# A change to a kernel

A Trainium2 kernel in Tile for eight cores. Each change is traced through the code before it is run; then its result is given, and at the end why.

## The inputs

From the reference program:

~~~python
kernel_name = 'mk_metaformer_d1_conv_nchw96_r2_35d614'
~~~

The reference program's inputs, by name, type and shape, before any split over the cores:

~~~text
x: bfloat16 [4, 48, 128, 128]
L0_conv_w_pc: bfloat16 [12, 12, 3, 3]
L0_conv_w_in: bfloat16 [254, 48, 1, 1]
L0_conv_fft_w: bfloat16 [254, 1, 1, 8, 5]
L0_conv_w_out: bfloat16 [48, 127, 1, 1]
L0_ffn_W1: bfloat16 [192, 48]
L0_ffn_b1: bfloat16 [192]
L0_ffn_W2: bfloat16 [48, 192]
L0_ffn_b2: bfloat16 [48]
~~~

## The kernel

This version passes the check below.

~~~python
import numpy as np
import concourse.bass as bass
from concourse import mybir
from concourse.libnrt import PhysicalAddress, logical_to_physical_core_id
from concourse.replica_groups import get_dma_mask_from_physical
ACT = mybir.ActivationFunctionType
ALU = mybir.AluOpType
AX = mybir.AxisListType
F32, F16, BF16, U16 = mybir.dt.float32, mybir.dt.float16, mybir.dt.bfloat16, mybir.dt.uint16
NODE = 128
MAGIC = float(2**31)
GS = 16.0
def input_shard_spec():
    return {"x": (("core_a", "core_b"), None, None, None)}
def _basis():
    n = np.arange(8)
    B, idx, seen = [], [], set()
    for k1 in range(8):
        for k2 in range(8):
            if (k1, k2) in seen:
                continue
            m = ((-k1) % 8, (-k2) % 8)
            seen |= {(k1, k2), m}
            ph = 2 * np.pi * (k1 * n[:, None] + k2 * n[None, :]) / 8
            kk = (k1, k2) if k2 <= 4 else m
            c, s = np.cos(ph).ravel(), np.sin(ph).ravel()
            B.append(c / np.linalg.norm(c))
            idx.append(kk)
            if m != (k1, k2):
                B.append(s / np.linalg.norm(s))
                idx.append(kk)
    return np.array(B), idx
def _constants():
    B, idx = _basis()
    F = np.zeros((8, 2, 8, 2, 64))
    for p in range(2):
        F[:, p, :, p, :] = B.T.reshape(8, 8, 64)
    F = F.reshape(128, 128)
    G = F.T * GS
    sel = np.zeros((128, 128))
    for f, (a, b) in enumerate(idx):
        for p in range(2):
            if b in (0, 4):
                sel[a * 5 + b, p * 64 + f] += 0.5 / GS
                sel[((-a) % 8) * 5 + b, p * 64 + f] += 0.5 / GS
            else:
                sel[a * 5 + b, p * 64 + f] += 1.0 / GS
    C = 48 * np.eye(48) - 1
    Cm = np.zeros((128, 96))
    Cm[0:48, 0:48] = C
    Cm[64:112, 48:96] = C
    msk = np.zeros((128, 8))
    ex = np.zeros((128, 128))
    for e in range(2):
        for k in range(48):
            msk[e * 64 + k, e * 4 + k // 12] = 1
            ex[k % 12, e * 64 + k] = 1
    return np.concatenate([Cm, np.eye(128), ex, msk, F, G, sel], axis=1).astype(np.float16)
def kernel(tc, ins, outs):
    nc = tc.nc
    x, out = ins["x"], outs[0]
    V, S, P, T = nc.vector, nc.scalar, nc.gpsimd, nc.tensor
    cdata = _constants()
    cdram = nc.inline_tensor(cdata, name="kconst")
    mk = np.zeros((2, 128, 2), np.float32)
    mk[1, 112:, 0] = 1.0
    mk[0, :16, 1] = 1.0
    mdram = nc.inline_tensor(mk, name="kmask")
    zdram = nc.inline_tensor(np.zeros((16, 2048), np.float32), name="kzero")
    with (
        tc.sbuf_pool(name="persist", bufs=1) as pp,
        tc.sbuf_pool(name="work", bufs=2) as wp,
        tc.psum_pool(name="ps", bufs=1) as ps,
    ):
        def bank(tag="m"):
            return ps.tile([128, 512], F32, name=tag, tag=tag, bufs={"z": 2, "ab": 3, "d": 1, "m": 2}[tag])
        def after(later, earlier):
            tc.add_manual_dep(later.ins, earlier.ins.name,
                              mybir.DependencyInfo(mybir.DependencyClass.NoSync, mybir.DependencyReason.DATA),
                              reason="accumulation groups of one bank in turn")
        pid = nc.sync.partition_id()
        half = nc.sync.snap(pid % 2)
        xr = pp.tile([128, 4, 8, 8, 16], BF16, name="xr")
        xs = pp.tile([128, 4, 8, 8, 16], BF16, name="xs")
        xh = pp.tile([48, 8, 8, 16], BF16, name="xh")
        masks = pp.tile([128, 2], F32, name="masks")
        cs = pp.tile([128, cdata.shape[1]], F16, name="cs")
        V.memset(xh[:], 0.0)
        NC1 = 96 + 128 + 128 + 8
        nc.scalar.dma_start(out=cs[:, 0:NC1], in_=cdram[:, 0:NC1])
        for p in (48, 112):
            nc.scalar.dma_start(out=xr[p:p + 16].rearrange("p q r w c -> p (q r w c)").bitcast(F32), in_=zdram[:, :])
        xv = x[0, :, bass.ds(half * 64, 64), :].rearrange("c (q s r) w -> c q s (r w)", q=4, s=2)
        for q0, q1 in ((0, 1), (1, 2), (2, 4)):
            for s in range(2):
                nc.sync.dma_start(out=xr[s * 64:s * 64 + 48, q0:q1].rearrange("p q r w c -> p q (r w c)"),
                                  in_=xv[:, q0:q1, s])
        for r in (0, 7):
            nc.sync.dma_start(out=xh[:, :, r, :],
                              in_=x[0, :, bass.ds(64 - half, 1), :].rearrange("c r (w k) -> c (r w) k", k=16))
        nc.sync.dma_start(out=masks[:], in_=mdram[bass.ds(half, 1), :, :].rearrange("o p k -> (o p) k"))
        Cm, I, Ex, Msk = cs[:, 0:96], cs[:, 96:224], cs[:, 224:352], cs[:, 352:360]
        Fm, Gm, Sel = cs[:, 360:488], cs[:, 488:616], cs[:, 616:744]
        wi = pp.tile([128, 2, 48], BF16, name="wi")
        fw = pp.tile([128, 2, 40], BF16, name="fw")
        wo = pp.tile([48, 128], BF16, name="wo")
        w1a = pp.tile([128, 48], BF16, name="w1a")
        w1c = pp.tile([64, 48], BF16, name="w1c")
        w2 = pp.tile([48, 192], BF16, name="w2")
        wpc = pp.tile([12, 12, 9], BF16, name="wpc")
        b1r = pp.tile([1, 192], BF16, name="b1r")
        b2r = pp.tile([1, 48], BF16, name="b2r")
        P.memset(wo[:, 96:128], 0.0)
        w_in, fft, w_out = ins["L0_conv_w_in"], ins["L0_conv_fft_w"], ins["L0_conv_w_out"]
        W1, b1, W2, b2 = ins["L0_ffn_W1"], ins["L0_ffn_b1"], ins["L0_ffn_W2"], ins["L0_ffn_b2"]
        w_in2 = w_in[:, :, :, :].rearrange("o c a b -> o (c a b)")
        fft2 = fft[:, :, :, :, :].rearrange("o a b r c -> o (a b r c)")
        nc.scalar.dma_start(out=wpc[:], in_=ins["L0_conv_w_pc"][:, :, :, :].rearrange("o i a b -> o i (a b)"))
        nc.scalar.dma_start(out=cs[:, NC1:], in_=cdram[:, NC1:])
        for h in range(2):
            nc.gpsimd.dma_start(out=wi[:, h, :], in_=w_in2[126 * h:126 * h + 128, :])
            nc.gpsimd.dma_start(out=fw[:, h, :], in_=fft2[126 * h:126 * h + 128, :])
        nc.scalar.dma_start(out=wo[:, 0:127], in_=w_out[:, :, :, :].rearrange("o c a b -> o (c a b)"))
        nc.scalar.dma_start(out=w1a[:], in_=W1[0:128, :])
        nc.scalar.dma_start(out=w1c[:], in_=W1[128:192, :])
        nc.scalar.dma_start(out=w2[:], in_=W2[:, :])
        nc.scalar.dma_start(out=b1r[:], in_=b1[:].rearrange("(o p) -> o p", o=1))
        nc.scalar.dma_start(out=b2r[:], in_=b2[:].rearrange("(o p) -> o p", o=1))
        def quant(dst, src):
            V.tensor_scalar(out=dst.bitcast(U16), in0=src.bitcast(U16), scalar1=MAGIC, scalar2=MAGIC,
                            op0=ALU.add, op1=ALU.subtract)
        xt = pp.tile([128, 4, 8, 2, 64], F16, name="xt")
        xt12 = pp.tile([128, 960], F16, name="xt12")
        P.memset(xt[:, :, :, :, 48:64], 0.0)
        x12 = xt12[:].rearrange("p (w g c) -> p w g c", w=8, g=10)
        ss = pp.tile([128, 80], F32, name="ss1")
        rst = pp.tile([128, 80], F32, name="rst1")
        neghalf = pp.tile([128, 16], F32, name="neghalf")
        eps1 = pp.tile([128, 1], F32, name="eps1")
        dummy = pp.tile([128, 2], F32, name="dummy")
        V.memset(eps1[:], 2304.0e-6)
        V.memset(neghalf[:], -0.5)
        S.activation(out=dummy[:, 0:1], in_=eps1[:], func=ACT.Sqrt)
        def rstd1(k):
            S.activation(out=rst[:, k], in_=ss[:, k], func=ACT.Sqrt, bias=eps1[:], scale=1.0 / 48)
            V.reciprocal(out=rst[:, k], in_=rst[:, k])
        def ln1(q):
            V.tensor_copy(out=xs[:, q].rearrange("p w r c -> p r w c"), in_=xr[:, q])
            dps = []
            for w0 in (0, 4):
                dp = bank()
                dps.append(dp)
                for j in range(4):
                    T.matmul(dp[:, j * 96:(j + 1) * 96], lhsT=xs[:, q, w0 + j].rearrange("p r c -> p (r c)"), rhs=Cm,
                             start=True, stop=True)
                k0 = q * 16 + w0 * 2
                sq = wp.tile([128, 384], F32, name="sq", bufs=4)
                S.activation(out=sq[:], in_=dp[:, 0:384], func=ACT.Square)
                V.tensor_reduce(out=ss[:, k0:k0 + 8], in_=sq[:].rearrange("p (k c) -> p k c", c=48), axis=AX.X, op=ALU.add)
            rstd1(slice(q * 16, q * 16 + 16))
            for w0, dp in zip((0, 4), dps):
                k0 = q * 16 + w0 * 2
                d4 = dp[:, 0:384].rearrange("p (w s c) -> p w s c", w=4, s=2)
                r4 = rst[:, k0:k0 + 8].rearrange("p (w s) -> p w s", s=2).unsqueeze(3)
                V.tensor_tensor(out=x12[:, w0:w0 + 4, 1 + 2 * q:3 + 2 * q, :], in0=d4[:, :, :, 0:12],
                                in1=r4.to_broadcast([128, 4, 2, 12]), op=ALU.mult)
                V.tensor_tensor(out=xt[:, q, w0:w0 + 4, :, 12:48], in0=d4[:, :, :, 12:48],
                                in1=r4.to_broadcast([128, 4, 2, 36]), op=ALU.mult)
        def ln1_halo():
            xhp = bank()
            for w in range(8):
                T.matmul(xhp[:, w * 48:(w + 1) * 48], lhsT=xh[:, w].rearrange("p r c -> p (r c)"), rhs=Cm[0:48, 0:48],
                         start=True, stop=True)
            sq = wp.tile([128, 384], F32, name="sq", bufs=4)
            S.activation(out=sq[:], in_=xhp[:, 0:384], func=ACT.Square)
            V.tensor_reduce(out=ss[:, 64:72], in_=sq[:].rearrange("p (w c) -> p w c", w=8), axis=AX.X, op=ALU.add)
            rstd1(slice(64, 72))
            for e in range(2):
                rm = pp.tile([128, 8], F32, name=f"rm{e}")
                V.tensor_scalar(out=rm[:], in0=rst[:, 64:72], scalar1=masks[:, e:e + 1], scalar2=None, op0=ALU.mult)
                V.tensor_tensor(out=x12[:, :, 9 * e, :],
                                in0=xhp[:, 0:384].rearrange("p (w c) -> p w c", w=8)[:, :, 0:12],
                                in1=rm[:].unsqueeze(2).to_broadcast([128, 8, 12]), op=ALU.mult)
        wblk = pp.tile([128, 9, 2, 64], F16, name="wblk")
        P.memset(wblk[:], 0.0)
        w12 = pp.tile([12, 9, 12], F16, name="w12")
        def conv_weights():
            wa = bank()
            for t in range(9):
                T.matmul(wa[0:12, t * 12:(t + 1) * 12], lhsT=wpc[:, :, t], rhs=I[0:12, 0:12], start=True, stop=True)
            V.tensor_copy(out=w12[:].rearrange("p t o -> p (t o)"), in_=wa[0:12, 0:108])
            wb = bank()
            T.matmul(wb[:, 0:108], lhsT=Ex[0:12, :], rhs=w12[:].rearrange("p t o -> p (t o)"), start=True, stop=True)
            for e in range(2):
                V.tensor_tensor(
                    out=wblk[:, :, e, 0:48].rearrange("p t (g o) -> p t g o", g=4),
                    in0=wb[:, 0:108].rearrange("p (t o) -> p t o", o=12).unsqueeze(2).to_broadcast([128, 9, 4, 12]),
                    in1=Msk[:, e * 4:e * 4 + 4].unsqueeze(1).unsqueeze(3).to_broadcast([128, 9, 4, 12]), op=ALU.mult)
        XPs, cvs = [], []
        for h in range(2):
            XPs.append(pp.tile([128, 6, 130], F16, name=f"XP{h}"))
            cvs.append(pp.tile([128, 8, 64], F16, name=f"cv{h}"))
            P.memset(XPs[h][:], 0.0)
        def conv(h):
            XP, cv = XPs[h], cvs[h]
            for w0 in (0, 4):
                tp = bank()
                prev = None
                for j in range(4):
                    b = (w0 + j) * 120 + (1 + 4 * h) * 12
                    for e in range(2):
                        rows = slice(e * 64, e * 64 + 48)
                        c0 = j * 96
                        own = (16, 96, 0, 80) if e == 0 else (0, 80, 48, 128)
                        halo = (0, 16, -12, 112, 128) if e == 0 else (80, 96, 12, 0, 16)
                        m = T.matmul(tp[rows, c0 + own[0]:c0 + own[1]], lhsT=xt12[:, b:b + 48],
                                     rhs=I[:, own[2]:own[3]], start=True, stop=True)
                        T.matmul(tp[rows, c0 + halo[0]:c0 + halo[1]], lhsT=xt12[:, b + halo[2]:b + halo[2] + 48],
                                 rhs=I[:, halo[3]:halo[4]], start=True, stop=True)
                for e in range(2):
                    rows = slice(e * 64, e * 64 + 48)
                    S.copy(out=XP[rows, :, 1 + w0 * 16:65 + w0 * 16].rearrange("p r (w c) -> p w r c", c=16),
                           in_=tp[rows, 0:384].rearrange("p (w r c) -> p w r c", w=4, r=6))
            cp = bank()
            for t in range(9):
                dy, dx = t // 3, t % 3
                T.matmul(cp[:], lhsT=wblk[:, t].rearrange("p e c -> p (e c)"),
                         rhs=XP[:, dy:dy + 4, dx:dx + 128], start=t == 0, stop=t == 8)
            S.copy(out=cv[:].rearrange("p w (r c) -> p r w c", r=4),
                   in_=cp[:].rearrange("p (r w c) -> p r w c", r=4, w=8))
            tb = bank()
            for w in range(8):
                for e in range(2):
                    T.matmul(tb[e * 64:e * 64 + 64, w * 48:w * 48 + 48], lhsT=cv[:, w], rhs=I[:, e * 64:e * 64 + 48],
                             start=True, stop=True)
            for k in range(2):
                S.copy(out=xt[:, 2 * h + k, :, :, 0:12],
                       in_=tb[:, 0:384].rearrange("p (w k s c) -> p k w s c", w=8, k=2, s=2)[:, k])
        WinT = pp.tile([128, 2, 2, 128], F16, name="WinT")
        fwT = pp.tile([40, 2, 128], F16, name="fwT")
        Wf = pp.tile([128, 256], F32, name="Wf")
        woT = pp.tile([128, 2, 128], F16, name="woT")
        cwT = pp.tile([128, 48], F16, name="cwT")
        w1r = pp.tile([128, 3, 128], F16, name="w1r")
        W1T = pp.tile([128, 3, 128], F16, name="W1T")
        w2r = pp.tile([128, 3, 128], F16, name="w2r")
        W2T = pp.tile([128, 3, 128], F16, name="W2T")
        bq = pp.tile([128, 3], F32, name="bq")
        b16 = pp.tile([128, 3], F16, name="b16")
        for t in (WinT, woT, w1r, w2r, fwT, b16):
            P.memset(t[:], 0.0)
        def weights_a():
            wps = bank()
            for d in range(2):
                r = slice(d * 64, d * 64 + 48)
                for h in range(2):
                    T.matmul(wps[r, h * 128:h * 128 + 127], lhsT=wi[:, h, :], rhs=I[:, h:h + 127], start=True, stop=True)
                V.tensor_copy(out=WinT[r, d, :, 0:127],
                              in_=wps[r, 0:256].rearrange("p (h c) -> p h c", h=2)[:, :, 0:127])
            fps = bank()
            for h in range(2):
                T.matmul(fps[0:40, h * 128:h * 128 + 127], lhsT=fw[:, h, :], rhs=I[:, h:h + 127], start=True, stop=True)
            V.tensor_copy(out=fwT[:, :, 0:127], in_=fps[0:40, 0:256].rearrange("p (h c) -> p h c", h=2)[:, :, 0:127])
            fps2 = bank()
            T.matmul(fps2[:, 0:256], lhsT=Sel[0:40, :], rhs=fwT[:].rearrange("p h c -> p (h c)"), start=True, stop=True)
            V.tensor_copy(out=Wf[:], in_=fps2[:, 0:256])
        def weights_b():
            wps = bank()
            T.matmul(wps[:, 0:48], lhsT=wo[:, :], rhs=I[0:48, 0:48], start=True, stop=True)
            T.matmul(wps[:, 64:112], lhsT=wo[:, :], rhs=Cm[0:48, 0:48], start=True, stop=True)
            S.mul(out=woT[:, 0, 0:48], in_=wps[:, 0:48], mul=GS)
            S.mul(out=woT[:, 1, 64:112], in_=wps[:, 0:48], mul=GS)
            S.mul(out=cwT[:], in_=wps[:, 64:112], mul=GS)
            w1p, w2p, bp = bank(), bank(), bank()
            T.matmul(w2p[:, 0:48], lhsT=w2[:, 0:128], rhs=I[0:48, 0:48], start=True, stop=True)
            T.matmul(bp[:, 0:1], lhsT=b1r[:, 0:128], rhs=I[0:1, 0:1], start=True, stop=True)
            for d in range(2):
                r, rf = slice(d * 64, d * 64 + 48), slice(d * 64, d * 64 + 64)
                T.matmul(w1p[r, 0:128], lhsT=w1a[:], rhs=I, start=True, stop=True)
                T.matmul(w1p[r, 128:192], lhsT=w1c[:], rhs=I[0:64, 0:64], start=True, stop=True)
                S.copy(out=w1r[r, d, :], in_=w1p[r, 0:128])
                S.copy(out=w1r[r, 2, d * 64:d * 64 + 64], in_=w1p[r, 128:192])
                T.matmul(w2p[rf, 64:112], lhsT=w2[:, 128:192], rhs=I[0:48, 0:48], start=True, stop=True)
                S.copy(out=w2r[:, d, d * 64:d * 64 + 48], in_=w2p[:, 0:48])
                S.copy(out=w2r[rf, 2, d * 64:d * 64 + 48], in_=w2p[rf, 64:112])
                T.matmul(bp[rf, 1:2], lhsT=b1r[:, 128:192], rhs=I[0:1, 0:1], start=True, stop=True)
                T.matmul(bp[r, 2:3], lhsT=b2r[:, :], rhs=I[0:1, 0:1], start=True, stop=True)
                S.copy(out=b16[r, 2:3], in_=bp[r, 2:3])
            S.copy(out=b16[:, 0:2], in_=bp[:, 0:2])
            quant(W1T[:], w1r[:])
            quant(W2T[:], w2r[:])
            quant(b16[:], b16[:])
            V.tensor_copy(out=bq[:], in_=b16[:])
        tqs = []
        for k in range(3):
            tqs.append(pp.tile([128, 4, 2, 64], F16, name=f"tq{k}"))
            P.memset(tqs[k][:, :, :, 48:64], 0.0)
        XF, zf, g, dps, rs2, tT, h16, hq, yb, obs = {}, {}, {}, {}, {}, {}, {}, {}, {}, {}
        xsf = xs[:].rearrange("p q w r c -> p (q w) (r c)")
        xtf = xt[:].rearrange("p q w s c -> p (q w) (s c)")
        def dft(u):
            fp = bank()
            for j in range(4):
                T.matmul(fp[:, j * 128:(j + 1) * 128], lhsT=xtf[:, u * 4 + j], rhs=Fm, start=True, stop=True)
            XF[u] = wp.tile([128, 4, 128], F16, name="XF")
            S.copy(out=XF[u][:].rearrange("p w f -> p (w f)"), in_=fp[:])
            zf[u] = wp.tile([128, 4, 2, 256], F16, name="zf")
            g[u] = wp.tile([128, 2, 4, 128], F16, name="g", bufs=4)
        def spec(u, j):
            zp = bank("z")
            T.matmul(zp[:], lhsT=XF[u][:, j, :], rhs=WinT[:].rearrange("p s h c -> p (s h c)"), start=True, stop=True)
            V.tensor_tensor(out=zf[u][:, j], in0=zp[:].rearrange("p (s c) -> p s c", s=2),
                            in1=Wf[:].unsqueeze(1).to_broadcast([128, 2, 256]), op=ALU.mult)
        def gate(u, s):
            ap_, bp_ = bank("ab"), bank("ab")
            for k, t in ((0, ap_), (1, bp_)):
                for j in range(4):
                    T.matmul(t[:, j * 128:(j + 1) * 128], lhsT=zf[u][:, j, s, k * 128:k * 128 + 128], rhs=Gm,
                             start=True, stop=True)
            ga = wp.tile([128, 512], F16, name="ga")
            S.activation(out=ga[:], in_=ap_[:], func=ACT.Gelu)
            V.scalar_tensor_tensor(out=g[u][:, s].rearrange("p w k -> p (w k)"), in0=bp_[:],
                                   scalar=1.0 / GS, in1=ga[:], op0=ALU.mult, op1=ALU.mult)
        def ln2_stats(u):
            dp = dps[u] = bank("d")
            prev = None
            for j in range(4):
                for s in range(2):
                    c0 = j * 96 + s * 48
                    m0 = T.matmul(dp[:, c0:c0 + 48], lhsT=xsf[:, u * 4 + j], rhs=Cm[:, s * 48:s * 48 + 48],
                                  start=True, stop=False)
                    m1 = T.matmul(dp[:, c0:c0 + 48], lhsT=g[u][:, s, j], rhs=cwT[:], start=False, stop=True)
                    if prev is not None:
                        after(m0, prev)
                    prev = m1
            sq2 = wp.tile([128, 384], F32, name="sq2")
            ss2 = wp.tile([128, 8], F32, name="ss2")
            rs2[u] = wp.tile([128, 8], F32, name="rs2")
            S.activation(out=sq2[:], in_=dp[:, 0:384], func=ACT.Square)
            V.tensor_reduce(out=ss2[:], in_=sq2[:].rearrange("p (k c) -> p k c", c=48), axis=AX.X, op=ALU.add)
            P.tensor_scalar(out=rs2[u][:], in0=ss2[:], scalar1=1.0 / 48, scalar2=2304.0e-5, op0=ALU.mult, op1=ALU.add)
            P.tensor_tensor(out=rs2[u][:], in0=rs2[u][:], in1=neghalf[:, 0:8], op=ALU.pow)
        def ln2_norm(u):
            tn = wp.tile([128, 4, 2, 48], F16, name="tn")
            V.tensor_tensor(out=tn[:], in0=dps[u][:, 0:384].rearrange("p (w s c) -> p w s c", w=4, s=2),
                            in1=rs2[u][:].rearrange("p (w s) -> p w s", s=2).unsqueeze(3).to_broadcast([128, 4, 2, 48]),
                            op=ALU.mult)
            quant(tqs[u % 3][:, :, :, 0:48], tn[:])
        def ffn_in(u):
            tp = bank()
            for j in range(4):
                T.matmul(tp[:, j * 128:(j + 1) * 128], lhsT=tqs[u % 3][:, j].rearrange("p s c -> p (s c)"), rhs=I,
                         start=True, stop=True)
            tT[u] = wp.tile([128, 512], F16, name="tT")
            S.copy(out=tT[u][:], in_=tp[:])
            h16[u] = wp.tile([128, 3, 512], F16, name="h16")
            hq[u] = wp.tile([128, 3, 512], F16, name="hq")
        def ffn_h(u, m):
            hps = bank()
            T.matmul(hps[:], lhsT=W1T[:, m], rhs=tT[u][:], start=True, stop=True)
            S.copy(out=h16[u][:, m], in_=hps[:])
        def relu(u, m):
            k, c = (slice(0, 2), 0) if m == 0 else (slice(2, 3), 1)
            V.tensor_scalar(out=h16[u][:, k], in0=h16[u][:, k], scalar1=bq[:, c:c + 1], scalar2=0.0, op0=ALU.add, op1=ALU.max)
            if m:
                quant(hq[u][:], h16[u][:])
        def ffn_out(u):
            yp = bank()
            for m in range(3):
                T.matmul(yp[:], lhsT=W2T[:, m], rhs=hq[u][:, m], start=m == 0, stop=m == 2)
            y16 = wp.tile([128, 512], F16, name="y16")
            S.copy(out=y16[:], in_=yp[:])
            yb[u] = wp.tile([128, 512], F16, name="yb")
            V.tensor_scalar(out=yb[u][:], in0=y16[:], scalar1=bq[:, 2:3], scalar2=None, op0=ALU.add)
        def result(u):
            q, w0 = u // 2, u % 2 * 4
            if u % 2 == 0:
                obs[q] = wp.tile([128, 8, 8, 16], BF16, name="ob")
            xp2 = bank()
            for s in range(2):
                T.matmul(xp2[:], lhsT=woT[:, s], rhs=g[u][:, s].rearrange("p w k -> p (w k)"), start=s == 0, stop=False)
            T.matmul(xp2[:], lhsT=I, rhs=xs[:, q, w0:w0 + 4].rearrange("p w r c -> p (w r c)"), start=False, stop=True)
            V.tensor_tensor(out=obs[q][:, :, w0:w0 + 4, :].rearrange("p r w c -> p w r c"),
                            in0=xp2[:].rearrange("p (w r c) -> p w r c", w=4, r=8),
                            in1=yb[u][:].rearrange("p (w r c) -> p w r c", w=4, r=8), op=ALU.add)
        def step(t):
            u, v, w = t, t - 1, t - 2
            U, VV, W = 0 <= u < 8, 0 <= v < 8, 0 <= w < 8
            if U:
                spec(u, 0)
            if W:
                ln2_norm(w)
            if U:
                spec(u, 1)
            if VV:
                gate(v, 0)
            if W:
                ffn_in(w)
            if U:
                spec(u, 2)
            if VV:
                gate(v, 1)
            if W:
                ffn_h(w, 0)
                ffn_h(w, 1)
            if U:
                spec(u, 3)
            if W:
                relu(w, 0)
                ffn_h(w, 2)
                relu(w, 1)
            if 0 <= u + 1 < 8:
                dft(u + 1)
            if VV:
                ln2_stats(v)
            if W:
                ffn_out(w)
                result(w)
        recv = pp.tile([128, 8, 4, 1024], BF16, name="recv")
        ov = out[:, :, :, :].rearrange("b c (h q s r) w -> q s c b h (r w)", h=2, q=4, s=2)
        def send(cc, q, ob):
            obf = ob[:].rearrange("p r w c -> p (r w c)")
            for arm in tc.SwitchCoreId([mybir.EngineType.Pool, mybir.EngineType.SP], n=NODE):
                me = arm.logical % 8
                root = logical_to_physical_core_id(arm.logical - me, arm.node_id_4, trn_type="TRN2")
                if me == 0:
                    n = sum(
                        get_dma_mask_from_physical(
                            logical_to_physical_core_id(arm.logical + r, arm.node_id_4, trn_type="TRN2"), root
                        ).bit_count() for r in range(1, 8))
                    for s in range(2):
                        nc.sync.dma_start(out=ov[q, s, :, 0, 0], in_=obf[s * 64:s * 64 + 48])
                    if q == 0:
                        cc.wait_entry_barrier(synchronizes=[recv[:]])
                    cc.wait_inc(cc.sems[q], n, acquire=[recv[:]])
                    for s in range(2):
                        r = slice(s * 64, s * 64 + 48)
                        nc.sync.dma_start(out=ov[q, s, :, :, 1], in_=recv[r, 1:8:2, q])
                        nc.sync.dma_start(out=ov[q, s, :, 1:4, 0], in_=recv[r, 2:8:2, q])
                else:
                    pa = PhysicalAddress.from_phys(root, node_id=arm.node_id_4)
                    cc.remote_dma(recv[:, me, q, :], obf,
                                  remote_sem=cc.sems[q], pid=pa.pnc, routing_id=pa.rid,
                                  dma_engine_mask=get_dma_mask_from_physical(int(arm) % 128, root))
        with tc.collective(replica_groups=[list(range(8))], shared_outs=[recv[:]], sems=4) as cc:
            conv_weights()
            ln1(0)
            ln1(1)
            ln1_halo()
            ln1(2)
            conv(0)
            ln1(3)
            S.activation(out=dummy[:, 1:2], in_=rst[:, 63:64], func=ACT.Gelu)
            weights_a()
            weights_b()
            ENG = {mybir.EngineType.PE, mybir.EngineType.Activation, mybir.EngineType.DVE}
            with tc.manual_schedule(engines=ENG):
                dft(0)
                conv(1)
                for q in range(4):
                    for t in ((0, 1, 2, 3), (4, 5), (6, 7), (8, 9))[q]:
                        step(t)
                    send(cc, q, obs[q])
~~~

## The check

Each version is built for the chip and then run in the instruction-level simulator with its race detector on. The run must end, and the outputs must be finite and agree with the reference within bounds. A version can fail by a data race, a semaphore race, a deadlock, NaN or inf, wrong values, a read of memory that it has not written, or a refusal by the build. The simulator fills memory that was never written with NaN and refuses most reads of bytes that still belong to an earlier tile. Tile gives a tile its slot at its first write; tiles of one tag take their slots in the order in which the code first writes them, while other ready work may be reordered; a deadlock over slots is found when the kernel is built.

## Change 1, to the kernel above

~~~diff
--- before.py
+++ after.py
@@ -87,18 +87,21 @@
         cs = pp.tile([128, cdata.shape[1]], F16, name="cs")
         V.memset(xh[:], 0.0)
         NC1 = 96 + 128 + 128 + 8
+        wpc = pp.tile([12, 12, 9], BF16, name="wpc")
         nc.scalar.dma_start(out=cs[:, 0:NC1], in_=cdram[:, 0:NC1])
+        nc.scalar.dma_start(out=wpc[:], in_=ins["L0_conv_w_pc"][:, :, :, :].rearrange("o i a b -> o i (a b)"))
         for p in (48, 112):
             nc.scalar.dma_start(out=xr[p:p + 16].rearrange("p q r w c -> p (q r w c)").bitcast(F32), in_=zdram[:, :])
         xv = x[0, :, bass.ds(half * 64, 64), :].rearrange("c (q s r) w -> c q s (r w)", q=4, s=2)
-        for q0, q1 in ((0, 1), (1, 2), (2, 4)):
+        for q0, q1 in ((0, 1), (1, 2), (2, 3), (3, 4)):
             for s in range(2):
                 nc.sync.dma_start(out=xr[s * 64:s * 64 + 48, q0:q1].rearrange("p q r w c -> p q (r w c)"),
                                   in_=xv[:, q0:q1, s])
-        for r in (0, 7):
-            nc.sync.dma_start(out=xh[:, :, r, :],
-                              in_=x[0, :, bass.ds(64 - half, 1), :].rearrange("c r (w k) -> c (r w) k", k=16))
-        nc.sync.dma_start(out=masks[:], in_=mdram[bass.ds(half, 1), :, :].rearrange("o p k -> (o p) k"))
+            if q0 == 1:
+                for r in (0, 7):
+                    nc.sync.dma_start(out=xh[:, :, r, :],
+                                      in_=x[0, :, bass.ds(64 - half, 1), :].rearrange("c r (w k) -> c (r w) k", k=16))
+                nc.sync.dma_start(out=masks[:], in_=mdram[bass.ds(half, 1), :, :].rearrange("o p k -> (o p) k"))
         Cm, I, Ex, Msk = cs[:, 0:96], cs[:, 96:224], cs[:, 224:352], cs[:, 352:360]
         Fm, Gm, Sel = cs[:, 360:488], cs[:, 488:616], cs[:, 616:744]
         wi = pp.tile([128, 2, 48], BF16, name="wi")
@@ -107,7 +110,6 @@
         w1a = pp.tile([128, 48], BF16, name="w1a")
         w1c = pp.tile([64, 48], BF16, name="w1c")
         w2 = pp.tile([48, 192], BF16, name="w2")
-        wpc = pp.tile([12, 12, 9], BF16, name="wpc")
         b1r = pp.tile([1, 192], BF16, name="b1r")
         b2r = pp.tile([1, 48], BF16, name="b2r")
         P.memset(wo[:, 96:128], 0.0)
@@ -115,24 +117,24 @@
         W1, b1, W2, b2 = ins["L0_ffn_W1"], ins["L0_ffn_b1"], ins["L0_ffn_W2"], ins["L0_ffn_b2"]
         w_in2 = w_in[:, :, :, :].rearrange("o c a b -> o (c a b)")
         fft2 = fft[:, :, :, :, :].rearrange("o a b r c -> o (a b r c)")
-        nc.scalar.dma_start(out=wpc[:], in_=ins["L0_conv_w_pc"][:, :, :, :].rearrange("o i a b -> o i (a b)"))
-        nc.scalar.dma_start(out=cs[:, NC1:], in_=cdram[:, NC1:])
+        nc.sync.dma_start(out=cs[:, NC1:], in_=cdram[:, NC1:])
         for h in range(2):
             nc.gpsimd.dma_start(out=wi[:, h, :], in_=w_in2[126 * h:126 * h + 128, :])
             nc.gpsimd.dma_start(out=fw[:, h, :], in_=fft2[126 * h:126 * h + 128, :])
-        nc.scalar.dma_start(out=wo[:, 0:127], in_=w_out[:, :, :, :].rearrange("o c a b -> o (c a b)"))
-        nc.scalar.dma_start(out=w1a[:], in_=W1[0:128, :])
-        nc.scalar.dma_start(out=w1c[:], in_=W1[128:192, :])
-        nc.scalar.dma_start(out=w2[:], in_=W2[:, :])
-        nc.scalar.dma_start(out=b1r[:], in_=b1[:].rearrange("(o p) -> o p", o=1))
-        nc.scalar.dma_start(out=b2r[:], in_=b2[:].rearrange("(o p) -> o p", o=1))
+        nc.sync.dma_start(out=wo[:, 0:127], in_=w_out[:, :, :, :].rearrange("o c a b -> o (c a b)"))
+        nc.sync.dma_start(out=w1a[:], in_=W1[0:128, :])
+        nc.sync.dma_start(out=w1c[:], in_=W1[128:192, :])
+        nc.sync.dma_start(out=w2[:], in_=W2[:, :])
+        nc.sync.dma_start(out=b1r[:], in_=b1[:].rearrange("(o p) -> o p", o=1))
+        nc.sync.dma_start(out=b2r[:], in_=b2[:].rearrange("(o p) -> o p", o=1))
         def quant(dst, src):
             V.tensor_scalar(out=dst.bitcast(U16), in0=src.bitcast(U16), scalar1=MAGIC, scalar2=MAGIC,
                             op0=ALU.add, op1=ALU.subtract)
         xt = pp.tile([128, 4, 8, 2, 64], F16, name="xt")
-        xt12 = pp.tile([128, 960], F16, name="xt12")
+        xt12 = pp.tile([128, 976], F16, name="xt12")
         P.memset(xt[:, :, :, :, 48:64], 0.0)
-        x12 = xt12[:].rearrange("p (w g c) -> p w g c", w=8, g=10)
+        V.memset(xt12[:], 0.0)
+        x12 = xt12[:, 0:960].rearrange("p (w g c) -> p w g c", w=8, g=10)
         ss = pp.tile([128, 80], F32, name="ss1")
         rst = pp.tile([128, 80], F32, name="rst1")
         neghalf = pp.tile([128, 16], F32, name="neghalf")
@@ -144,12 +146,11 @@
         def rstd1(k):
             S.activation(out=rst[:, k], in_=ss[:, k], func=ACT.Sqrt, bias=eps1[:], scale=1.0 / 48)
             V.reciprocal(out=rst[:, k], in_=rst[:, k])
-        def ln1(q):
-            V.tensor_copy(out=xs[:, q].rearrange("p w r c -> p r w c"), in_=xr[:, q])
-            dps = []
-            for w0 in (0, 4):
-                dp = bank()
-                dps.append(dp)
+        dp1 = {}
+        def ln1_stats(q, tags):
+            (V.tensor_copy if q < 2 else P.tensor_copy)(out=xs[:, q].rearrange("p w r c -> p r w c"), in_=xr[:, q])
+            dp1[q] = [bank(t) for t in tags]
+            for w0, dp in zip((0, 4), dp1[q]):
                 for j in range(4):
                     T.matmul(dp[:, j * 96:(j + 1) * 96], lhsT=xs[:, q, w0 + j].rearrange("p r c -> p (r c)"), rhs=Cm,
                              start=True, stop=True)
@@ -158,16 +159,17 @@
                 S.activation(out=sq[:], in_=dp[:, 0:384], func=ACT.Square)
                 V.tensor_reduce(out=ss[:, k0:k0 + 8], in_=sq[:].rearrange("p (k c) -> p k c", c=48), axis=AX.X, op=ALU.add)
             rstd1(slice(q * 16, q * 16 + 16))
-            for w0, dp in zip((0, 4), dps):
-                k0 = q * 16 + w0 * 2
-                d4 = dp[:, 0:384].rearrange("p (w s c) -> p w s c", w=4, s=2)
-                r4 = rst[:, k0:k0 + 8].rearrange("p (w s) -> p w s", s=2).unsqueeze(3)
-                V.tensor_tensor(out=x12[:, w0:w0 + 4, 1 + 2 * q:3 + 2 * q, :], in0=d4[:, :, :, 0:12],
-                                in1=r4.to_broadcast([128, 4, 2, 12]), op=ALU.mult)
-                V.tensor_tensor(out=xt[:, q, w0:w0 + 4, :, 12:48], in0=d4[:, :, :, 12:48],
-                                in1=r4.to_broadcast([128, 4, 2, 36]), op=ALU.mult)
+        def ln1_norm(q):
+            d4 = [dp[:, 0:384].rearrange("p (w s c) -> p w s c", w=4, s=2) for dp in dp1[q]]
+            r4 = [rst[:, q * 16 + k * 8:q * 16 + k * 8 + 8].rearrange("p (w s) -> p w s", s=2).unsqueeze(3) for k in range(2)]
+            for k in range(2):
+                V.tensor_tensor(out=x12[:, k * 4:k * 4 + 4, 1 + 2 * q:3 + 2 * q, :], in0=d4[k][:, :, :, 0:12],
+                                in1=r4[k].to_broadcast([128, 4, 2, 12]), op=ALU.mult)
+            for k in range(2):
+                V.tensor_tensor(out=xt[:, q, k * 4:k * 4 + 4, :, 12:48], in0=d4[k][:, :, :, 12:48],
+                                in1=r4[k].to_broadcast([128, 4, 2, 36]), op=ALU.mult)
         def ln1_halo():
-            xhp = bank()
+            xhp = bank("d")
             for w in range(8):
                 T.matmul(xhp[:, w * 48:(w + 1) * 48], lhsT=xh[:, w].rearrange("p r c -> p (r c)"), rhs=Cm[0:48, 0:48],
                          start=True, stop=True)
@@ -182,7 +184,7 @@
                                 in0=xhp[:, 0:384].rearrange("p (w c) -> p w c", w=8)[:, :, 0:12],
                                 in1=rm[:].unsqueeze(2).to_broadcast([128, 8, 12]), op=ALU.mult)
         wblk = pp.tile([128, 9, 2, 64], F16, name="wblk")
-        P.memset(wblk[:], 0.0)
+        P.memset(wblk[:, :, :, 48:64], 0.0)
         w12 = pp.tile([12, 9, 12], F16, name="w12")
         def conv_weights():
             wa = bank()
@@ -200,38 +202,37 @@
         for h in range(2):
             XPs.append(pp.tile([128, 6, 130], F16, name=f"XP{h}"))
             cvs.append(pp.tile([128, 8, 64], F16, name=f"cv{h}"))
-            P.memset(XPs[h][:], 0.0)
-        def conv(h):
-            XP, cv = XPs[h], cvs[h]
+            P.memset(XPs[h][:, :, 0:130:129], 0.0)
+        def conv_in(h):
+            XP = XPs[h]
             for w0 in (0, 4):
                 tp = bank()
-                prev = None
                 for j in range(4):
                     b = (w0 + j) * 120 + (1 + 4 * h) * 12
                     for e in range(2):
-                        rows = slice(e * 64, e * 64 + 48)
+                        rows = slice(e * 64, e * 64 + 64)
                         c0 = j * 96
                         own = (16, 96, 0, 80) if e == 0 else (0, 80, 48, 128)
                         halo = (0, 16, -12, 112, 128) if e == 0 else (80, 96, 12, 0, 16)
-                        m = T.matmul(tp[rows, c0 + own[0]:c0 + own[1]], lhsT=xt12[:, b:b + 48],
-                                     rhs=I[:, own[2]:own[3]], start=True, stop=True)
-                        T.matmul(tp[rows, c0 + halo[0]:c0 + halo[1]], lhsT=xt12[:, b + halo[2]:b + halo[2] + 48],
+                        T.matmul(tp[rows, c0 + own[0]:c0 + own[1]], lhsT=xt12[:, b:b + 64],
+                                 rhs=I[:, own[2]:own[3]], start=True, stop=True)
+                        T.matmul(tp[rows, c0 + halo[0]:c0 + halo[1]], lhsT=xt12[:, b + halo[2]:b + halo[2] + 64],
                                  rhs=I[:, halo[3]:halo[4]], start=True, stop=True)
-                for e in range(2):
-                    rows = slice(e * 64, e * 64 + 48)
-                    S.copy(out=XP[rows, :, 1 + w0 * 16:65 + w0 * 16].rearrange("p r (w c) -> p w r c", c=16),
-                           in_=tp[rows, 0:384].rearrange("p (w r c) -> p w r c", w=4, r=6))
-            cp = bank()
+                S.copy(out=XP[:, :, 1 + w0 * 16:65 + w0 * 16].rearrange("p r (w c) -> p w r c", c=16),
+                       in_=tp[:, 0:384].rearrange("p (w r c) -> p w r c", w=4, r=6))
+        def conv_taps(h, tag):
+            cp = bank(tag)
             for t in range(9):
                 dy, dx = t // 3, t % 3
                 T.matmul(cp[:], lhsT=wblk[:, t].rearrange("p e c -> p (e c)"),
-                         rhs=XP[:, dy:dy + 4, dx:dx + 128], start=t == 0, stop=t == 8)
-            S.copy(out=cv[:].rearrange("p w (r c) -> p r w c", r=4),
+                         rhs=XPs[h][:, dy:dy + 4, dx:dx + 128], start=t == 0, stop=t == 8)
+            S.copy(out=cvs[h][:].rearrange("p w (r c) -> p r w c", r=4),
                    in_=cp[:].rearrange("p (r w c) -> p r w c", r=4, w=8))
+        def conv_back(h):
             tb = bank()
             for w in range(8):
                 for e in range(2):
-                    T.matmul(tb[e * 64:e * 64 + 64, w * 48:w * 48 + 48], lhsT=cv[:, w], rhs=I[:, e * 64:e * 64 + 48],
+                    T.matmul(tb[e * 64:e * 64 + 64, w * 48:w * 48 + 48], lhsT=cvs[h][:, w], rhs=I[:, e * 64:e * 64 + 48],
                              start=True, stop=True)
             for k in range(2):
                 S.copy(out=xt[:, 2 * h + k, :, :, 0:12],
@@ -271,7 +272,7 @@
             S.mul(out=woT[:, 0, 0:48], in_=wps[:, 0:48], mul=GS)
             S.mul(out=woT[:, 1, 64:112], in_=wps[:, 0:48], mul=GS)
             S.mul(out=cwT[:], in_=wps[:, 64:112], mul=GS)
-            w1p, w2p, bp = bank(), bank(), bank()
+            w1p, w2p, bp = bank("ab"), bank("ab"), bank()
             T.matmul(w2p[:, 0:48], lhsT=w2[:, 0:128], rhs=I[0:48, 0:48], start=True, stop=True)
             T.matmul(bp[:, 0:1], lhsT=b1r[:, 0:128], rhs=I[0:1, 0:1], start=True, stop=True)
             for d in range(2):
@@ -309,8 +310,13 @@
         def spec(u, j):
             zp = bank("z")
             T.matmul(zp[:], lhsT=XF[u][:, j, :], rhs=WinT[:].rearrange("p s h c -> p (s h c)"), start=True, stop=True)
-            V.tensor_tensor(out=zf[u][:, j], in0=zp[:].rearrange("p (s c) -> p s c", s=2),
-                            in1=Wf[:].unsqueeze(1).to_broadcast([128, 2, 256]), op=ALU.mult)
+            if j % 2 == 0:
+                V.tensor_tensor(out=zf[u][:, j], in0=zp[:].rearrange("p (s c) -> p s c", s=2),
+                                in1=Wf[:].unsqueeze(1).to_broadcast([128, 2, 256]), op=ALU.mult)
+            else:
+                zc = wp.tile([128, 2, 256], F16, name="zc", bufs=4)
+                S.copy(out=zc[:].rearrange("p s c -> p (s c)"), in_=zp[:])
+                P.tensor_tensor(out=zf[u][:, j], in0=zc[:], in1=Wf[:].unsqueeze(1).to_broadcast([128, 2, 256]), op=ALU.mult)
         def gate(u, s):
             ap_, bp_ = bank("ab"), bank("ab")
             for k, t in ((0, ap_), (1, bp_)):
@@ -337,7 +343,13 @@
             ss2 = wp.tile([128, 8], F32, name="ss2")
             rs2[u] = wp.tile([128, 8], F32, name="rs2")
             S.activation(out=sq2[:], in_=dp[:, 0:384], func=ACT.Square)
-            V.tensor_reduce(out=ss2[:], in_=sq2[:].rearrange("p (k c) -> p k c", c=48), axis=AX.X, op=ALU.add)
+            s3 = sq2[:].rearrange("p (k c) -> p k c", c=48)
+            n = 24
+            while n >= 3:
+                P.tensor_tensor(out=s3[:, :, 0:n], in0=s3[:, :, 0:n], in1=s3[:, :, n:2 * n], op=ALU.add)
+                n //= 2
+            P.tensor_tensor(out=s3[:, :, 0], in0=s3[:, :, 0], in1=s3[:, :, 1], op=ALU.add)
+            P.tensor_tensor(out=ss2[:], in0=s3[:, :, 0], in1=s3[:, :, 2], op=ALU.add)
             P.tensor_scalar(out=rs2[u][:], in0=ss2[:], scalar1=1.0 / 48, scalar2=2304.0e-5, op0=ALU.mult, op1=ALU.add)
             P.tensor_tensor(out=rs2[u][:], in0=rs2[u][:], in1=neghalf[:, 0:8], op=ALU.pow)
         def ln2_norm(u):
@@ -443,21 +455,31 @@
                                   remote_sem=cc.sems[q], pid=pa.pnc, routing_id=pa.rid,
                                   dma_engine_mask=get_dma_mask_from_physical(int(arm) % 128, root))
         with tc.collective(replica_groups=[list(range(8))], shared_outs=[recv[:]], sems=4) as cc:
-            conv_weights()
-            ln1(0)
-            ln1(1)
-            ln1_halo()
-            ln1(2)
-            conv(0)
-            ln1(3)
-            S.activation(out=dummy[:, 1:2], in_=rst[:, 63:64], func=ACT.Gelu)
-            weights_a()
-            weights_b()
             ENG = {mybir.EngineType.PE, mybir.EngineType.Activation, mybir.EngineType.DVE}
             with tc.manual_schedule(engines=ENG):
+                conv_weights()
+                ln1_stats(0, ("ab", "ab"))
+                ln1_stats(1, ("z", "z"))
+                ln1_norm(0)
+                ln1_stats(2, ("ab", "m"))
+                ln1_norm(1)
+                ln1_halo()
+                ln1_norm(2)
+                conv_in(0)
+                ln1_stats(3, ("z", "z"))
+                S.activation(out=dummy[:, 1:2], in_=rst[:, 63:64], func=ACT.Gelu)
+                weights_a()
+                weights_b()
+                conv_taps(0, "ab")
+                ln1_norm(3)
+                conv_back(0)
                 dft(0)
-                conv(1)
                 for q in range(4):
                     for t in ((0, 1, 2, 3), (4, 5), (6, 7), (8, 9))[q]:
+                        if t == 1:
+                            conv_in(1)
+                            conv_taps(1, "ab")
                         step(t)
+                        if t == 1:
+                            conv_back(1)
                     send(cc, q, obs[q])
~~~

### Trace

1. The hunks in order.
 - `wpc` moves to the front; the `xr` load for q 2–3 splits in two; the `xh` and `masks` loads move under `if q0 == 1`.
 - `cs[:, NC1:]`, `wo`, `w1a`, `w1c`, `w2`, `b1r`, `b2r` load from `nc.sync`.
 - `xt12` grows to 976 columns and gets a `V.memset`; `x12` views 0:960.
 - `ln1` splits into `ln1_stats(q, tags)` and `ln1_norm(q)`; the `xs` copy for q 2, 3 goes to GpSimd; `xhp` uses tag "d".
 - The memsets of `wblk` and `XP` shrink; `conv` splits in three, with 64 rows per half instead of 48.
 - `w1p`, `w2p` use tag "ab".
 - `spec` sends odd j through a new tile `zc` and GpSimd.
 - The `ss2` reduction becomes a GpSimd tree.
 - The prologue enters `manual_schedule`, reordered, with conv(1) around step 1.

2. Loads. Does every moved load still run once, with a legal cast? The q pairs are (0,1), (1,2), (2,3), (3,4), covering 0..3; `q0 == 1` occurs once, so both `xh` rows and `masks` load once. The weights went through the scalar HWDGE queue and now use the sync HWDGE queue; the Trainium skill (DMA) ties casts to SWDGE, and neither queue is that, so dtype legality is unchanged. `wo[:, 0:127]` overlaps the Pool memset of 96:128; both are accesses of one tracked tile, so Tile orders them.

3. The wider conv reads. Do 64-column slices leave `xt12` or read unwritten bytes? Smallest start: h=0, w=0, b=12, halo −12 gives 0:64. Middle: h=0, w=4, b=492, e=1 halo gives 504:568. Largest: h=1, w=7, b=840+60=900; own ends at 964, e=1 halo is 912:976. The tile has 976 columns and `V.memset(xt12[:], 0.0)` writes them all.

4. Which groups must be final by then? For h=0 the useful 48 columns are groups 0..5: halo 0 from `ln1_halo`, 1,2 from q0, 3,4 from q1, 5 from q2. `ln1_norm(2)` precedes `conv_in(0)`. The 16 extra columns reach group 6 and four columns of group 7, the latter still zero. `ln1_norm(3)` writes 7,8 later on DVE, a tracked write after read. `conv_in(1)` comes after `ln1_norm(3)` and the halo, so groups 4..9 are final.

5. Do the extra 16 rows per half corrupt the convolution? They land in XP rows 48–63 and 112–127 as finite values. Their weights are `wblk` rows there: `Ex` columns 48–63 and 112–127 are zero, so `wb` is zero, and `msk` is zero too. `V.tensor_tensor` writes columns 0:48 for both e on all 128 partitions; the memset covers 48:64. All of `wblk` is written, and finite times zero adds nothing.

6. XP coverage. `0:130:129` names columns 0 and 129. The copies write 1:65 and 65:129, on all 128 partitions and six rows. In PSUM, per j, own and halo cover 0..95 in both halves (16–96 plus 0–16; 0–80 plus 80–96), rows 0:64 and 64:128. Nothing unwritten is read. Each matmul has `start=True, stop=True`; the Trainium skill's PSUM page says `first_mm` clears bits and not data, so neighbouring columns survive.

7. Banks: z 2, ab 3, d 1, m 2, eight in all. Can an in-order engine wait for a slot freed later in its own stream?
 - ab: stats 0 takes two, stats 2 the third; norms 0 and 2 free them before `w2p`, `w1p`. `conv_taps(0)` has a free third. `conv_taps(1)` runs before step 1, and step 0 has no gate.
 - z: stats 1 takes two, freed by norm 1; stats 3 takes them again, freed by norm 3 before step 0's `spec`.
 - m: `wa`, `wb` end in conv_weights; stats 2 takes one, freed at norm 2; conv_in(0) takes its first bank beside it or after it and its second after it. `weights_a`, `weights_b`, `conv_back`, `dft` each free by copies written before the next need.
 - d: `xhp` ends in `ln1_halo`, long before `ln2_stats(0)`.
 No backward wait appears.

8. Stats order. `sq` has four slots: stats 0 and 1 fill them; stats 2 needs the reduces of stats 0, earlier on DVE. `rst` ranges are disjoint: 0:64 by q, halo 64:72. The dummy Gelu reads column 63, written by stats 3. Closed by program order.

9. GpSimd operands. The skill forbids it PSUM. `xr`, `xs`, `zc`, `Wf`, `sq2`, `ss2`, `zf` are all in SBUF. `zc` is written whole by `S.copy` before the read, [2,256] matching `zf[u][:, j]`. The same skill page warns that consecutive Pool instructions are no barrier between cores, but every operand here starts at partition 0 and stays in its own partitions, and Tile adds the dependency waits.

10. The tree: n = 24, 12, 6, 3, then 1 ends the loop. 48 terms fold to three; `s0 += s1`, then `ss2 = s0 + s2`. Output 0:n and second input n:2n are disjoint, all in fp32. The sum is right.

11. `zc` and cycles through Pool. Two `zc` per step with four slots: ACT in step t waits on the multiplies of step t−2, which need only `zc`, `Wf` and a `zf` slot. `zf[u]` (two slots) is freed by gate(u−2) in step u−1. Could a Pool `send` block ahead of these? Root waits for the seven others' q data, and those cores send after their own result, which needs nothing from root's later steps. `sq2` and `rs2` chains likewise point backwards. The extra fp16 rounding of z is of the size of the `zf` rounding; z is an LN-scaled spectrum, far from fp16 overflow.

12. Tokens for `dft`. dft(0) follows norm 0 and conv_back(0). dft(1..3) need q0, q1, from norms 0, 1 and conv_back(0). dft(4) is issued in step 3 and needs q2 columns 0:12, written by conv_back(1) after step 1. Columns 48:64 keep the Pool memset.

13. Weighing. Space grows by about 4 KiB in a budget with tens of KiB spare. The riskiest new access is the 64-wide read of `xt12` up to column 976 into XP rows meant to be ignored; the full memset and the zero `Msk` rows close it. Second is the Pool share of `spec`, closed by its backward-only dependencies. No fault remains, so the forecast is a pass, with residual doubt about how Pool work and sends interleave.

Verdict before the run: it passes the check (chance of passing: 86 in 100).

### Result

The version passed the check.

## Why change 1 passed

A near version deadlocked:

~~~text
concourse.bass_interp.DeadlockException: Deadlock detected!
Tile m_377 (needed by I-382, InstMatmult from kernel.py::280) is waiting for a slot of tag 'm' (without tag= or offset=, a tile's tag is its name) of pool 'ps' (bufs=2); all of that tag's slots are held by m_378, m_379.
If the tiles on a line above must be live at the same time, raise bufs= for their tag or give some of them another tag.
Core 0, ins I-383, InstMatmult from kernel.py::281 deadlocked waiting for instruction I-382, InstMatmult from kernel.py::280 to start in instruction I-383
[cut]
~~~

From that version to this one:

~~~diff
--- before.py
+++ after.py
@@ -134,5 +134,5 @@
         xt12 = pp.tile([128, 976], F16, name="xt12")
         P.memset(xt[:, :, :, :, 48:64], 0.0)
-        P.memset(xt12[:, 960:976], 0.0)
+        V.memset(xt12[:], 0.0)
         x12 = xt12[:, 0:960].rearrange("p (w g c) -> p w g c", w=8, g=10)
         ss = pp.tile([128, 80], F32, name="ss1")
@@ -273,5 +273,5 @@
             S.mul(out=woT[:, 1, 64:112], in_=wps[:, 0:48], mul=GS)
             S.mul(out=cwT[:], in_=wps[:, 64:112], mul=GS)
-            w1p, w2p, bp = bank(), bank(), bank()
+            w1p, w2p, bp = bank("ab"), bank("ab"), bank()
             T.matmul(w2p[:, 0:48], lhsT=w2[:, 0:128], rhs=I[0:48, 0:48], start=True, stop=True)
             T.matmul(bp[:, 0:1], lhsT=b1r[:, 0:128], rhs=I[0:1, 0:1], start=True, stop=True)
~~~

The tightest place is `weights_b`, now inside `manual_schedule`, which fixes the order of PE, Activation and DVE. Line `w1p, w2p, bp = bank("ab"), bank("ab"), bank()` keeps it right: tag "m" has two slots and serves only `wps`, whose copies end it, and `bp`. The "ab" tiles take slots that `ln1_norm(0)` and `ln1_norm(2)` have already freed.

The near version wrote `bank(), bank(), bank()`. By the code, `w2p` and `bp` are written first and are both used again at d=1, so they stay live across the first write of `w1p`. The message says this: m_377 waits while m_378 and m_379 hold both slots. The second hunk starts at line 273, which puts the `bank()` line at 275. Lines 280 and 281, which the message names for I-382 and I-383, are therefore the two matmuls into `w1p`, here at d=0, and m_377 is `w1p`. The d=1 uses that would release the slots stand behind I-382 in PE order.

The same three calls stand in the starting kernel, but `weights_b` there lies outside `manual_schedule`. The scheduler could therefore run every use of `w2p` or `bp` first and free a slot; no use of either depends on `w1p`. The deciding rule, more live tiles than slots under a fixed order, comes from the message and the code. The build found it, so nothing reached a chip.

The trace in hindsight. Step 7 decided it: it counts the slots z 2, ab 3, d 1, m 2 and notes that norms 0 and 2 free "ab" before `w2p` and `w1p`. It covers `weights_b` on "m" in one clause and does not say that three tiles there would exceed two slots, though its conclusion holds. Steps 3 to 6 close the wide `xt12` read, ending at column 976, with the full memset and zero weights. Two remarks are estimates: "far from fp16 overflow" in step 11 and "tens of KiB spare" in step 13. The pass shows that neither did harm in the simulator with these inputs, without measuring either, and it settles there the doubt about Pool work and sends.

To carry over. When code moves inside `manual_schedule`, count per tag the tiles whose uses straddle another tile's first write, against `bufs`. Outside it, reordering may have been all that freed a slot.
